# A change to a kernel

A Trainium2 kernel in Tile. Each change is traced through the code before it is run; then its result is given, and at the end why.

## The kernel

This version passes the check below. Parts that the changes do not touch are left out, as marked.

~~~python
import heapq
from contextlib import ExitStack
import concourse.bass as bass
import concourse.tile as tile
from concourse import mybir
from concourse.masks import make_identity
from concourse._compat import with_exitstack
F32 = mybir.dt.float32
F32R = mybir.dt.float32r
BF16 = mybir.dt.bfloat16
I32 = mybir.dt.int32
I16 = mybir.dt.int16
AF = mybir.ActivationFunctionType
ALU = mybir.AluOpType
AX = mybir.AxisListType
ET = mybir.EngineType
PSUM = bass.MemoryType.PSUM
DRAM = bass.MemoryType.DRAM
SYNC = mybir.DependencyInfo(mybir.DependencyClass.Sync, mybir.DependencyReason.DATA)
ORDERED = {ET.Pool, ET.DVE, ET.PE, ET.Activation}
P = 128
EPS = 1e-5
S = 4
TB = S * P
G = 8
NA = 4
RAMP = (0, 8, 24, 52)
EARLY = [-94, 10, 40, 75, 125]
FRONT, SCALE, MIX, WEIGHTS = 43.0, 1 / 40, 17.5, 10.0
XIN = 3
DEEP = 3
ENTERS = ((-19.5, 1.0, 0.5), (-17.5, 1.0, 0.5), (-5.5, 0.5, 0.5), (2.0, 0.7, 0.6), (6.5, 0.8, 0.8))
COLLECTS = ((-21.0, 1.0), (-20.999, 1.0), (-20.8, 0.2), (-13.0, 1.8), (0.5, 1.0))
LEAD, B1S, B2S, W2S, SCH0 = 30.0, -20.0, -3.0, 1.5, 0.1
ENTER, AHEAD, PART, SCHED, ZRS = 12.5, 6.0, 1.1, 0.12, 5
FULL = True
HOT, SPL, UB = 0, 1, 4
RB = 4
RSQRT = float(0x5F3759DF)
LOW = -1e30
class Plan:
    def __init__(self):
        self.heap, self.n, self.now = [], 0, 0.0
    def at(self, t, f):
        heapq.heappush(self.heap, (t, self.n, f))
        self.n += 1
    def follow(self, g, t0, scale=1.0, then=None):
        def step():
            try:
                t = next(g)
            except StopIteration:
                if then:
                    then()
                return
            self.at(t0 + scale * t, step)
        self.at(t0, step)
    def sequence(self, items):
        items = list(items)
        def go(i):
            if i < len(items):
                t, scale, g = items[i]
                self.follow(g, max(t, self.now), scale, lambda: go(i + 1))
        self.at(items[0][0], lambda: go(0))
    def run(self, until):
        while self.heap and self.heap[0][0] < until:
            self.now, _, f = heapq.heappop(self.heap)
            f()
class Turns:
    def __init__(self, n):
        self.n = n
    def take(self, t, k=1):
        while self.n < k:
            t += 0.5
            yield t
        self.n -= k
        return t
    def give(self, k=1):
        self.n += k
# ... lines 79 to 100 left out
):
    nc = tc.nc
    N, D = x.shape
    E = src.shape[0]
    NE, _, FF = W1.shape
    KC = D // P
    FC = FF // P
    H, HD = 8, D // 8
    NB = -(-N // TB)
    TE = E // P
    tail = E - TE * P
    NT = TE + (1 if tail else 0)
    NG = -(-NT // G)
    assert D == 2 * P and N % S == 0 and HD == 32
    def width(b):
        return min(TB, N - b * TB) // S
    def rows(t, b):
        w = width(b)
        return t[b * TB : b * TB + S * w, :].rearrange("(p s) d -> p s d", s=S)
    def row_bcast(v, n=None, off=0):
        n = n or v.shape[0]
        return bass.AP(tensor=v.tensor, offset=v.offset + off, ap=[[0, P], [1, n]])
    def f32(t):
        return t.bitcast(F32)
    def split(h, l, v):
        nc.scalar.copy(h, v)
        nc.vector.tensor_sub(l, v, f32(h))
    def products(ps, terms, first=True, last=True):
        for j, (a, b) in enumerate(terms):
            nc.tensor.matmul(
                ps, a, b, start=first and j == 0, stop=last and j == len(terms) - 1
            )
    dram = ctx.enter_context(tc.tile_pool(name="dram", bufs=1, space=DRAM))
    const = ctx.enter_context(tc.tile_pool(name="const", bufs=1))
    hw_d = dram.tile([N + P, D], F32, name="hw_d")
    acc_d = [dram.tile([N + P, D], F32, name=f"acc{a}_d") for a in range(NA)]
    mix_d = dram.tile([N, D], F32, name="mix_d")
    q_d = dram.tile([N, D], F32, name="q_d")
    ident = const.tile([P, P], F32, name="ident")
    make_identity(nc, ident)
    def rsqrt_steps(rs, ve, t, w):
        nc.vector.tensor_scalar(
            t[:w].bitcast(I32), ve[:w].bitcast(I32), 1, None, op0=ALU.arith_shift_right
        )
        yield
        nc.vector.tensor_scalar(
            rs[:w].bitcast(I32), t[:w].bitcast(I32), -1.0, RSQRT, op0=ALU.mult, op1=ALU.add
        )
        for _ in range(3):
            yield
            nc.vector.scalar_tensor_tensor(
                t[:w], rs[:w], -0.5, rs[:w], op0=ALU.mult, op1=ALU.mult
            )
            yield
            nc.vector.tensor_mul(t[:w], t[:w], ve[:w])
            yield
            nc.vector.scalar_tensor_tensor(
                rs[:w], t[:w], 1.5, rs[:w], op0=ALU.add, op1=ALU.mult
            )
    def layernorm_steps(pool, v, w):
        st = pool.tile([P, S, 6], F32, name="ln_st")
        mv = pool.tile([P, S, 2], F32, name="ln_mv")
# ... lines 163 to 169 left out
        ve = pool.tile([P, S], F32, name="ln_ve")
        nc.vector.tensor_scalar(ve[:w], mv[:w, :, 1], EPS, None, op0=ALU.add)
        yield
        rs = pool.tile([P, S], F32, name="ln_rs")
        t = pool.tile([P, S], F32, name="ln_t")
        yield from rsqrt_steps(rs, ve, t, w)
        for s in range(S):
            if s % 2 == 0:
                yield
            nc.vector.tensor_scalar(
                v[:w, s], v[:w, s], mv[:w, s, 0:1], rs[:w, s : s + 1],
                op0=ALU.subtract, op1=ALU.mult,
            )
    edge = ExitStack()
    ed = edge.enter_context(tc.tile_pool(name="ed", bufs=2, side="right"))
    pse = edge.enter_context(tc.tile_pool(name="pse", bufs=2, space=PSUM))
    mixing = ExitStack()
    mx = mixing.enter_context(tc.tile_pool(name="mx", bufs=1, side="right"))
    front = ExitStack()
    wts = front.enter_context(tc.tile_pool(name="wts", bufs=1))
    fr = front.enter_context(tc.tile_pool(name="fr", bufs=1))
    src_f = ed.tile([P, NG * G], F32, name="src_f", bufs=1)
    w_t = ed.tile([P, NG * G], F32, name="w_t", bufs=1)
    astray = ed.tile([P, TE // P + 2], F32, name="astray", bufs=1)
    nc.gpsimd.memset(astray, 0.0)
    def need(g):
        return min(NB, (G * P * g * N // E + P + P // 2) // TB + 1)
    xin = {}
    def load_x(b):
        xin[b] = fr.tile([P, S, D], F32, name="xin", bufs=XIN)
        nc.sync.dma_start(xin[b][: width(b)], rows(x, b))
    load_x(0)
    wg_raw = fr.tile([P, KC, D], F32, name="wraw", bufs=5)
    nc.scalar.dma_start(wg_raw, gnn_W.rearrange("(kc p) o -> p kc o", p=P))
    first_i = ed.tile([1, NG], I32, name="first_i", bufs=1)
    nc.sync.dma_start(
        first_i, bass.AP(tensor=dst.tensor, offset=dst.offset, ap=[[0, 1], [G * P, NG]])
    )
    assert N < 1 << 15
    EP = max(p for p in range(1, P + 1) if E % p == 0)
    ends_d = [dram.tile([E], I16, name=f"{v}16_d") for v in ("src", "dst")]
    wide = []
    for v in (src, dst):
        wide.append(fr.tile([EP, E // EP], I32, name="wide", bufs=2))
        nc.sync.dma_start(wide[-1], v.rearrange("(p e) -> p e", p=EP))
        if v is src:
            load_x(1)
    def narrow():
        for v, to in zip(wide, ends_d):
            n = fr.tile([EP, E // EP], I16, name="narrow", bufs=2)
            nc.vector.tensor_copy(n, v)
            nc.scalar.dma_start(to.rearrange("(p e) -> p e", p=EP), n)
    pts, pms = Turns(1), Turns(2)
    CH = P
    def load_table(j):
        t0 = j * CH
        n = min(CH, TE - t0)
        raw = []
        for a, (v, dt) in enumerate(((src, I32), (dst, I32), (edge_weight, F32))):
            r = ed.tile([CH, P], dt, name=f"raw{a}", bufs=1)
            nc.sync.dma_start(
                r[:n], v[t0 * P : (t0 + n) * P].rearrange("(t e) -> t e", e=P)
            )
            raw.append(r)
        return raw, t0, n
    def find_astray(rel, total=None):
        under = ed.tile([P, CH], F32, name="under", bufs=1)
        n, m = rel.shape
        nc.vector.tensor_scalar(under[:n, :m], rel, 0.0, None, op0=ALU.is_lt)
        nc.vector.scalar_tensor_tensor(
            rel, rel, float(P) - 0.5, under[:n, :m], op0=ALU.is_gt, op1=ALU.add,
            **({} if total is None else dict(accum_out=total)),
        )
    def table(j, raw, t0, n):
        g0 = t0 // G
        t = 0.0
        for a, to in enumerate((src_f, None, w_t)):
            f = raw[a]
            if a < 2:
                f = ed.tile([CH, P], F32, name="rawf", bufs=1)
                nc.vector.tensor_copy(f[:n], raw[a][:n])
            t = yield from pts.take(t)
            pt = pse.tile([P, TB], F32, name="pt", bufs=1)
            nc.tensor.transpose(pt[:, :n], f[:n], ident[:n, :n])
            t += 1
            yield t
            if a == 1:
                rel = ed.tile([P, CH], F32, name="rel", bufs=1)
                whole = n // G * G
                nc.vector.tensor_sub(
                    rel[:, :whole].rearrange("p (g k) -> p g k", k=G),
                    pt[:, :whole].rearrange("p (g k) -> p g k", k=G),
                    first_bc[:, g0 : g0 + whole // G].unsqueeze(2).to_broadcast(
                        [P, whole // G, G]
                    ),
                )
                if whole < n:
                    g = g0 + whole // G
                    nc.vector.tensor_sub(
                        rel[:, whole:n],
                        pt[:, whole:n],
                        first_bc[:, g : g + 1].to_broadcast([P, n - whole]),
                    )
                find_astray(rel[:, :n], astray[:, j : j + 1])
            else:
                nc.vector.tensor_copy(to[:, t0 : t0 + n], pt[:, :n])
            pts.give()
            t += 1
            yield t
# ... lines 279 to 281 left out
    tail_i = ed.tile([P, 2], I32, name="tail_i", bufs=1)
    tail_f = ed.tile([P, 2], F32, name="tail_f", bufs=1)
    for t in (src_f, w_t):
        nc.gpsimd.memset(t[:, TE:], 0.0)
    if tail:
        for a, v in enumerate((src, dst)):
            nc.sync.dma_start(
                tail_i[:tail, a : a + 1], v[TE * P :].rearrange("(p o) -> p o", o=1)
            )
        nc.sync.dma_start(
            w_t[:tail, TE : TE + 1], edge_weight[TE * P :].rearrange("(p o) -> p o", o=1)
        )
    whw = [wts.tile([P, KC, D], F32R, name=f"whw{i}") for i in range(2)]
    split(whw[0], whw[1], wg_raw)
    wk = [wts.tile([P, KC, D], F32R, name=f"wk{i}") for i in range(2)]
    wvT = wts.tile([P, KC, D], F32, name="wvT")
    wqT = [wts.tile([P, KC, D], F32R, name=f"wqT{i}") for i in range(2)]
    wpT = wts.tile([P, KC, D], F32, name="wpT")
    others = []
    for v, to in ((Wkv[:D], wk), (Wq, wqT), (Wkv[D:], wvT), (Wproj, wpT)):
        raw = fr.tile([P, KC, D], F32, name="wraw", bufs=5)
        nc.scalar.dma_start(raw, v.rearrange("(oc p) c -> p oc c", p=P))
        others.append((raw, to))
    def other_weights():
        t = 0.0
        for raw, to in others:
            for kc in range(KC):
                t = yield from pts.take(t)
                pt = pse.tile([P, TB], F32, name="pt", bufs=1)
                for oc in range(KC):
                    nc.tensor.transpose(
                        pt[:, oc * P : (oc + 1) * P], raw[:, oc, kc * P : (kc + 1) * P], ident
                    )
                if isinstance(to, list):
                    split(to[0][:, kc], to[1][:, kc], pt[:, :D])
                else:
                    nc.scalar.copy(to[:, kc], pt[:, :D])
                pts.give()
                t += 1
                yield t
    NP = max(p for p in range(1, P + 1) if N % p == 0)
    PIECES = N // NP // 4
    assert N == NP * PIECES * 4
    zero = fr.tile([P, 4, D], F32, name="zero")
    nc.gpsimd.memset(zero, 0.0)
    bias = fr.tile([P, 4, D], F32, name="bias")
    b_in = fr.tile([P, 2, D], F32, name="b_in")
    nc.scalar.dma_start(b_in[:, 0], row_bcast(gnn_b))
    nc.scalar.dma_start(b_in[:, 1], row_bcast(bproj))
    inits = []
    def init_acc(a):
        nc.sync.dma_start(acc_d[a][N:, :], zero[:, 0])
        for i in range(PIECES):
            def piece(t):
                r = t[:N, :].rearrange("(p r) d -> p r d", p=NP)
                return r[:, 4 * i : 4 * i + 4]
            of = piece(x) if a == 0 else (bias if a == 1 else zero)[:NP]
            ins = nc.sync.dma_start(piece(acc_d[a]), of).ins
            inits.append(ins)
            if len(inits) > DEEP:
                tc.add_manual_dep(ins, inits[-1 - DEEP].name, SYNC, reason="pace")
            yield i
    nc.sync.dma_start(hw_d[N:, :], zero[:, 0])
    first_f = ed.tile([1, NG], F32, name="first_f", bufs=1)
    cap = ed.tile([1, NG], F32, name="cap", bufs=1)
    first_bc = ed.tile([P, NG], F32, name="first_bc", bufs=1)
    row_of = ed.tile([P, NG], F32, name="row_of", bufs=1)
    upto = ed.tile([P, P], F32, name="upto", bufs=1)
    spare = ed.tile([P, 1], F32, name="spare", bufs=1)
    lane = const.tile([P, 1], F32, name="lane")
    one_col = const.tile([P, 1], F32, name="one_col")
    nc.gpsimd.memset(one_col, 1.0)
    def tables():
        g = 0
        while g < NG:
            e = g
            while e < NG and need(e) == need(g):
                e += 1
            nc.gpsimd.memset(cap[:, g:e], float(N if need(g) == NB else need(g) * TB - P))
            g = e
        nc.vector.tensor_tensor(first_f, first_i, cap, op=ALU.min)
        nc.vector.tensor_copy(first_i, first_f)
        one_row = ed.tile([1, P], F32, name="one_row", bufs=1)
        nc.gpsimd.memset(one_row, 1.0)
        pt = pse.tile([P, TB], F32, name="pt", bufs=1)
        nc.tensor.matmul(pt[:, :NG], one_row, first_f, start=True, stop=True)
        nc.vector.tensor_copy(first_bc, pt[:, :NG])
        lane_i = ed.tile([P, 1], I32, name="lane_i", bufs=1)
        nc.gpsimd.iota(lane_i, pattern=[[0, 1]], base=0, channel_multiplier=1)
        nc.vector.tensor_copy(lane, lane_i)
        nc.vector.tensor_scalar(row_of, first_bc, lane, None, op0=ALU.add)
        nc.gpsimd.memset(upto, 1.0)
        nc.gpsimd.affine_select(
            out=upto, in_=upto, compare_op=ALU.is_ge, fill=0.0, base=0,
            pattern=[[-1, P]], channel_multiplier=1,
        )
        spare_i = ed.tile([P, 1], I32, name="spare_i", bufs=1)
        nc.gpsimd.iota(spare_i, pattern=[[0, 1]], base=N, channel_multiplier=1)
        nc.vector.tensor_copy(spare, spare_i)
        for _ in table(0, *raw0):
            pass
        if tail:
            nc.vector.tensor_copy(tail_f[:tail], tail_i[:tail])
            nc.vector.tensor_copy(src_f[:tail, TE : TE + 1], tail_f[:tail, 0:1])
            nc.vector.tensor_sub(
                tail_f[:tail, 1:2], tail_f[:tail, 1:2], first_bc[:tail, NG - 1 : NG]
# ... lines 388 to 390 left out
    ksum_p = wts.tile([P, 2, D], F32, name="ksum_p")
    nc.gpsimd.memset(ksum_p, 0.0)
    pctx = pse.tile([P, KC, D], F32, name="pctx", bufs=1)
    normed, done = set(), [0]
    def norm_steps(b):
        t = 0.0
        while b not in xin:
            t += 0.5
            yield t
        for _ in layernorm_steps(fr, xin[b], width(b)):
            t += 0.5
            yield t
        normed.add(b)
    def front_steps(b):
        w = width(b)
        t = 0.0
        while b not in normed:
            t += 0.5
            yield t
        xb = xin.pop(b)
        xh = fr.tile([P, KC, TB], F32R, name="xh")
        xl = fr.tile([P, KC, TB], F32R, name="xl")
        for kc in range(KC):
            t = yield from pts.take(t)
            pt = pse.tile([P, TB], F32, name="pt", bufs=1)
            if w < P:
                nc.vector.memset(pt, 0.0)
            for s in range(S):
                nc.tensor.transpose(
                    pt[:, s * P : s * P + w], xb[:w, s, kc * P : (kc + 1) * P], ident[:w, :w]
                )
# ... lines 422 to 427 left out
        def product(s0, wt):
            ps = pse.tile([P, 2, D], F32, name="pm")
            for s in range(2):
                c = slice((s0 + s) * P, (s0 + s + 1) * P)
                products(
                    ps[:, s],
                    [
# ... lines 435 to 438 left out
                )
            return ps
        hwb = fr.tile([P, S, D], F32, name="hwb")
        for s0 in range(0, S, 2):
# ... lines 443 to 447 left out
            pms.give()
        ins = nc.sync.dma_start(rows(hw_d, b), hwb[:w]).ins
        tc.declare_no_dep(ins, group="window", reason="rows beyond the earlier windows")
        done[0] = b + 1
        if b == 0:
# ... lines 453 to 459 left out
        qb = fr.tile([P, S, D], F32, name="qb")
        queue = []
# ... lines 462 to 465 left out
        for i in range(len(queue) + 2):
# ... lines 467 to 469 left out
            if 0 <= i - 1 < len(queue):
                s0, wt = queue[i - 1]
                ps, ex = flow.pop(i - 1)
                if wt is wk:
                    to = fr.tile([P, 2, D], F32, name="kt")
# ... lines 475 to 481 left out
            if i < len(queue):
                ps = flow[i][0]
                ex = fr.tile([P, 2, D], F32, name="ex", bufs=2)
# ... lines 485 to 503 left out
    mixw = [mx.tile([P, KC, D], F32R, name=f"mixw{i}") for i in range(2)]
    ksum = mx.tile([P, D], F32, name="ksum")
    def contexts():
        t = 0.0
        t = yield from pms.take(t, 2)
        ones = fr.tile([P, P], F32, name="ones")
        nc.vector.memset(ones, 1.0)
        pk = pse.tile([P, D], F32, name="pm")
        for s in range(2):
            nc.tensor.matmul(pk, ones, ksum_p[:, s], start=s == 0, stop=s == 1)
        kx = fr.tile([P, KC, D], F32, name="kx")
# ... lines 515 to 518 left out
        pT = pse.tile([P, KC, KC, P], F32, name="pm")
# ... lines 520 to 524 left out
        kxT = fr.tile([P, KC, KC, P], F32, name="kxT")
# ... lines 526 to 528 left out
        pc = pse.tile([P, KC, P], F32, name="pm")
# ... lines 530 to 537 left out
        cs = fr.tile([P, KC, P], F32, name="cs")
# ... lines 539 to 544 left out
        pT = pse.tile([P, KC, P], F32, name="pm")
# ... lines 546 to 549 left out
        cT = fr.tile([P, KC, P], F32, name="cT")
# ... lines 551 to 553 left out
        pM = pse.tile([P, KC, D], F32, name="pm")
# ... lines 555 to 560 left out
    def mix_load(b):
        w = width(b)
        qb = mx.tile([P, S, D], F32, name="qin", bufs=2)
        nc.sync.dma_start(qb[:w], rows(q_d, b))
        return qb
    mixin = {}
    def mix_steps(b):
        w = width(b)
        qb = mixin.pop(b)
        xb = mx.tile([P, S, D], F32, name="mb", bufs=2)
        t = 0.0
        den = mx.tile([P, S, H], F32, name="den")
        for s0 in range(0, S, 2):
            s2 = slice(s0, s0 + 2)
            qk = mx.tile([P, 2, D], F32, name="eq")
# ... lines 576 to 592 left out
        for s in range(S):
            q4 = qb[:w, s].rearrange("p (h d) -> p h d", h=H)
            nc.vector.tensor_mul(
                q4, q4, den[:w, s].unsqueeze(2).to_broadcast([w, H, HD])
            )
            t += 0.5
            yield t
        qh = mx.tile([P, KC, TB], F32R, name="qh")
        ql = mx.tile([P, KC, TB], F32R, name="ql")
        for kc in range(KC):
            t = yield from pts.take(t)
            pt = pse.tile([P, TB], F32, name="pt", bufs=1)
            if w < P:
                nc.vector.memset(pt, 0.0)
            for s in range(S):
                nc.tensor.transpose(
                    pt[:, s * P : s * P + w], qb[:w, s, kc * P : (kc + 1) * P], ident[:w, :w]
                )
# ... lines 611 to 616 left out
        for s0 in range(0, S, 2):
            t = yield from pms.take(t)
            po = pse.tile([P, 2, D], F32, name="pm")
            for s in range(2):
                c = slice((s0 + s) * P, (s0 + s + 1) * P)
                products(
                    po[:, s],
                    [
# ... lines 625 to 632 left out
            pms.give()
        nc.sync.dma_start(rows(mix_d, b), xb[:w])
    wins, sbcs, dbcs, hots, wregs = {}, {}, {}, {}, {}
    def group_load(g):
        assert done[0] >= need(g), (g, done[0], need(g))
        if g % RB == 0:
            m = min(RB, NG - g)
            _, rv = nc.values_load_multi_w_load_instructions(
                first_i[:, g : g + m], engines=[ET.SP], min_val=0, max_val=N,
                skip_runtime_bounds_check_because="dst is a node, and the windows end P beyond",
            )
            for i in range(m):
                wregs[g + i] = rv[i]
        raw = ed.tile([P, D], F32, name="win")
        ins = nc.sync.dma_start(raw, hw_d[bass.ds(wregs.pop(g), P), :]).ins
        tc.add_to_no_dep_group("window", ins)
        n = min(G * P, E - g * G * P)
        sb = ed.tile([P, G * P], I16, name="sbc", bufs=3)
        db = ed.tile([P, G * P], I16, name="dbc", bufs=3)
        if n < G * P:
            nc.gpsimd.memset(db, -1)
        nc.sync.dma_start(db[:, :n], row_bcast(ends_d[1], n, g * G * P))
        nc.sync.dma_start(sb[:, :n], row_bcast(ends_d[0], n, g * G * P))
        wins[g], sbcs[g], dbcs[g] = raw, sb, db
    def group_split(g):
        h = ed.tile([P, D], F32R, name="winh")
        l = ed.tile([P, D], F32R, name="winl")
        split(h, l, wins[g])
        wins[g] = h, l
    def group_hot(g):
        hot = ed.tile([P, G * P], F32R, name="hot")
        nc.vector.tensor_scalar(
            hot, dbcs.pop(g), row_of[:, g : g + 1], None, op0=ALU.is_equal
        )
        hots[g] = hot
    def parts_of(t):
        return tail if t == TE else P
    equal, us, vs, idxs, cnts = {}, {}, {}, {}, {}
    def prepare(t):
        n = parts_of(t)
        eq = ed.tile([P, P], F32, name="eqm", bufs=10)
        k = t % G
        if t % 4 == 0:
            cnts[t // 4] = ed.tile([P, 4], F32, name="cnt", bufs=4)
            if t + 4 > TE:
                nc.vector.memset(cnts[t // 4], 0.0)
        nc.vector.scalar_tensor_tensor(
            eq[:n, :n], sbcs[t // G][:n, k * P : k * P + n], src_f[:n, t : t + 1],
            upto[:n, :n], op0=ALU.is_equal, op1=ALU.mult, accum_out=cnts[t // 4][:n, t % 4 : t % 4 + 1],
        )
        equal[t] = eq
    def index(q):
        t0, t1 = 4 * q, min(4 * q + 4, NT)
        m = t1 - t0
        to = ed.tile([P, 4], F32, name="to")
        idx = ed.tile([P, 4], I32, name="idx", bufs=4)
        nc.vector.tensor_scalar(
            to[:, :m], src_f[:, t0:t1], -1.0, spare, op0=ALU.mult, op1=ALU.add
        )
        nc.vector.scalar_tensor_tensor(
            to[:, :m], cnts.pop(q)[:, :m], 1.5, to[:, :m], op0=ALU.is_gt, op1=ALU.mult
        )
        nc.vector.tensor_add(idx[:, :m], to[:, :m], src_f[:, t0:t1])
        idxs[q] = idx
    def pair(t2):
        return [t for t in (2 * t2, 2 * t2 + 1) if t < NT]
    def make_U(t2):
        pu = pse.tile([P, 2, D], F32, name="pu")
        for t in pair(t2):
            g = t // G
            e = slice(t % G * P, t % G * P + P)
            products(pu[:, t % 2], [(hots[g][:, e], wins[g][i]) for i in range(2)])
        us[t2] = pu
    def weigh(t2):
        pu = us[t2]
        u = ed.tile([P, 2, D], F32, name="uw", bufs=3)
        for t in pair(t2):
            nc.scalar.activation(u[:, t % 2], pu[:, t % 2], AF.Copy, scale=w_t[:, t : t + 1])
        us[t2] = u
    def make_V(t2):
        pv = pse.tile([P, 2, D], F32, name="pv")
        u = us.pop(t2)
        for t in pair(t2):
            n = parts_of(t)
            nc.tensor.matmul(
                pv[:n, t % 2], equal.pop(t)[:n, :n], u[:n, t % 2], start=True, stop=True
            )
        vs[t2] = pv
    def scatter(t2):
        u = ed.tile([P, 2, D], F32, name="u", bufs=UB)
        pv = vs.pop(t2)
        ts = pair(t2)
        n = min(parts_of(t) for t in ts)
        if n == P:
            nc.scalar.copy(u[:, : len(ts)], pv[:, : len(ts)])
        else:
            for t in ts:
                nc.scalar.copy(u[: parts_of(t), t % 2], pv[: parts_of(t), t % 2])
        for t in ts:
            n = parts_of(t)
            nc.gpsimd.indirect_dma_start(
                out=acc_d[acc_of(t)],
                out_offset=bass.IndirectOffsetOnAxis(
                    ap=idxs[t // 4][:n, t % 4 : t % 4 + 1], axis=0
                ),
                in_=u[:n, t % 2],
                in_offset=None,
                compute_op=ALU.add,
            )
    def acc_of(t):
        return t % sum(t >= r for r in RAMP)
    plan = Plan()
    kv_ready = []
    def other():
        nc.vector.tensor_add(
            bias, *(b_in[:, i : i + 1].to_broadcast([P, 4, D]) for i in range(2))
        )
        yield from other_weights()
        kv_ready.append(1)
    NTAB = -(-TE // CH)
    CAP = N + P
    R = D + 1 + NE
    ZR = D + 16
    NO_TOKEN = 1 << 20
    NMAX = 64
    xs_d = dram.tile([NE * CAP + P, R], F32, name="xs_d")
    wgs = const.tile([P, KC, NE], F32, name="wgs")
    gb = const.tile([P, 2, NE], F32, name="gb")
    behind = const.tile([P, NE], F32, name="behind")
    below = const.tile([1, NE, NE], F32, name="below")
    ones = const.tile([P, P], BF16, name="ones")
    tri = const.tile([P, P], BF16, name="tri")
    tok0 = const.tile([P, S], I32, name="tok0")
    first = const.tile([P, NE], F32, name="first")
    base = const.tile([P, NE], F32, name="base")
    took = const.tile([1, NE], F32, name="took")
    slot = const.tile([1, NMAX], F32, name="slot")
    padrow = const.tile([P, R], F32, name="padrow")
    dot = const.tile([1, 1], F32, name="dot")
    def ffn_constants():
        nc.sync.dma_start(wgs, Wg.rearrange("(kc p) e -> p kc e", p=P))
        nc.sync.dma_start(gb[:, 0], row_bcast(bg))
        nc.sync.dma_start(gb[:, 1], row_bcast(gbias))
        nc.vector.tensor_add(gb[:, 0], gb[:, 0], gb[:, 1])
        def ramp(to, pattern, base):
            i = const.tile(list(to.shape), I32, name="ramp_" + to.name)
            nc.gpsimd.iota(i, pattern=pattern, base=base, channel_multiplier=0)
            nc.vector.tensor_copy(to, i)
        ramp(behind, [[-1, NE]], NE)
        ramp(first, [[CAP, NE]], 0)
        ramp(slot, [[1, NMAX]], 0)
        nc.gpsimd.memset(below, 1.0)
        nc.gpsimd.affine_select(
            out=below, in_=below, compare_op=ALU.is_ge, fill=0.0, base=0,
            pattern=[[1, NE], [-1, NE]], channel_multiplier=0,
        )
        nc.gpsimd.memset(ones, 1.0)
        nc.gpsimd.affine_select(
            out=tri, in_=ones, compare_op=ALU.is_gt, fill=0.0, base=0,
            pattern=[[1, P]], channel_multiplier=-1,
        )
        nc.gpsimd.iota(tok0, pattern=[[1, S]], base=0, channel_multiplier=S)
        nc.vector.tensor_copy(base, first)
        nc.vector.memset(took, 0.0)
        nc.gpsimd.memset(padrow, 0.0)
        nc.gpsimd.memset(padrow[:, D : D + 1].bitcast(I32), NO_TOKEN)
        nc.sync.dma_start(xs_d[NE * CAP :, :], padrow)
    weights = {}
    def early_weights():
        front.close()
        fw = ctx.enter_context(tc.tile_pool(name="fw", bufs=1))
        for n in ("w1h", "w1l"):
            weights[n] = fw.tile([P, NE, KC, FF], F32R, name=n)
        weights["w2h"] = fw.tile([P, NE, FC, D], F32R, name="w2h")
        t = 0.0
        for e in range(NE):
            for W, n in ((W1, "w1"), (W2, "w2")):
                v = mx.tile([P, 2, KC * FF // 2], F32, name="stage", bufs=2)
                nc.sync.dma_start(
                    v.rearrange("p a f -> p (a f)"), W[e].rearrange("(kc p) f -> p kc f", p=P)
                )
                h, l = (
                    n + i in weights
                    and weights[n + i][:, e].rearrange("p k f -> p (k f)").rearrange(
                        "p (a f) -> p a f", a=2
                    )
                    for i in "hl"
                )
                for i in range(2):
                    t += 1
                    yield t + 2
                    if l is False:
                        nc.scalar.copy(h[:, i], v[:, i])
                    else:
                        split(h[:, i], l[:, i], v[:, i])
        weights["early"] = True
    after_mix = ExitStack()
    zrs = []
    def more_weights():
# ... lines 832 to 836 left out
        early = ctx.enter_context(tc.tile_pool(name="early", bufs=1))
        stage = after_mix.enter_context(tc.tile_pool(name="stage", bufs=2, side="right"))
        w2l = weights["w2l"] = early.tile([P, NE, FC, D], F32R, name="w2l")
        for b in range(2):
            zrs.append(early.tile([P, S, ZR], F32, name=f"zr{b}"))
# ... lines 842 to 846 left out
        for i in range(len(turn) + 1):
            if i < len(turn):
                e, k = turn[i]
                v = vs[i] = stage.tile([P, D], F32, name="stage")
# ... lines 851 to 860 left out
        t0 = RAMP[a - 1] - 4
        plan.follow(init_acc(a), t0, (RAMP[a] - 4 - t0) / PIECES)
    plan.follow(other(), -84.0, 0.5)
    def start(b):
        if b < len(EARLY):
            return EARLY[b]
        return EARLY[-1] + FRONT * (b + 1 - len(EARLY))
    def scale(b):
        return SCALE * (start(b + 1) - start(b)) if b else 1.0
# ... lines 870 to 874 left out
    for j in range(1, NTAB):
        t0 = CH * j - 60.0
        def go(j=j, t0=t0):
            g = table(j, *load_table(j))
            plan.follow(g, t0 + 4.0, 2.0)
        plan.at(t0, go)
    MIXS = start(NB - 1) + FRONT + 8
    plan.follow(contexts(), MIXS, 1.0, lambda: plan.follow(early_weights(), plan.now, WEIGHTS))
    for b in range(NB):
        def pre(b=b):
            mixin[b] = mix_load(b)
# ... lines 886 to 891 left out
    total_i = const.tile([1, 1], I32, name="total_i")
    def count_astray():
        some = ed.tile([P, 1], F32, name="some", bufs=1)
        nc.vector.tensor_reduce(some, astray, axis=AX.X, op=ALU.add)
        pt = pse.tile([P, TB], F32, name="pt", bufs=1)
        nc.tensor.matmul(pt[:1, :1], some, one_col, start=True, stop=True)
        nc.vector.tensor_copy(total_i, pt[:1, :1])
    plan.at(NT - 20.0, count_astray)
    NPAIR = -(-NT // 2)
    with tc.manual_schedule(engines=ORDERED):
# ... lines 902 to 904 left out
        for p in range(-2, NPAIR + 2):
            now = 2 * p
            def run(f):
                if p >= 0:
                    plan.run(now + f)
            run(0.0)
            if p + 2 < NPAIR:
                for t in pair(p + 2):
                    prepare(t)
            if p >= 0 and p % 4 == 0 and p // 4 + 2 < NG:
                group_load(p // 4 + 2)
            if 0 <= p + 1 < NPAIR:
# ... lines 917 to 924 left out
            if 0 <= p - 2 < NPAIR:
                scatter(p - 2)
            if p + 2 < NPAIR and (p % 2 == 1 or p + 2 == NPAIR - 1):
                index((p + 2) // 2)
            if p >= 0 and p % 4 == SPL and p // 4 + 1 < NG:
                group_split(p // 4 + 1)
            if p >= 0 and p % 4 == HOT and p // 4 + 1 < NG:
                group_hot(p // 4 + 1)
        plan.run(1e9)
    def astray_tile(off, g, n):
        sc = ed.tile([P, 3], I32, name="ends")
        for a, v in enumerate((src, dst)):
            nc.sync.dma_start(
                sc[:n, a : a + 1], v[bass.ds(off, n)].rearrange("(p o) -> p o", o=1)
            )
        wc = ed.tile([P, 1], F32, name="weight")
        nc.sync.dma_start(wc[:n], edge_weight[bass.ds(off, n)].rearrange("(p o) -> p o", o=1))
        ef = ed.tile([P, 3], F32, name="ends_f")
        nc.vector.tensor_copy(ef[:n, :2], sc[:n, :2])
        nc.vector.tensor_sub(ef[:n, 2:], ef[:n, 1:2], first_bc[:n, bass.ds(g, 1)])
        find_astray(ef[:n, 2:])
        nc.vector.tensor_mul(wc[:n], wc[:n], ef[:n, 2:])
        rows_of = ed.tile([P, 2, D], F32, name="uw", bufs=3)
        nc.gpsimd.indirect_dma_start(
            out=rows_of[:n, 0],
            out_offset=None,
            in_=hw_d,
            in_offset=bass.IndirectOffsetOnAxis(ap=sc[:n, 1:2], axis=0),
        )
        nc.vector.tensor_scalar(rows_of[:n, 1], rows_of[:n, 0], wc[:n], None, op0=ALU.mult)
        pt = pse.tile([P, TB], F32, name="pt", bufs=1)
        nc.tensor.transpose(pt[:, :n], ef[:n, 0:1].to_broadcast([n, P]), ident[:n, :n])
        eq = ed.tile([P, P], F32, name="eqm", bufs=10)
        cn = ed.tile([P, 4], F32, name="cnt", bufs=4)
        nc.vector.scalar_tensor_tensor(
            eq[:n, :n], pt[:n, :n], ef[:n, 0:1], upto[:n, :n],
            op0=ALU.is_equal, op1=ALU.mult, accum_out=cn[:n, 0:1],
        )
        to = ed.tile([P, 4], F32, name="to")
        nc.vector.tensor_scalar(
            to[:n, :1], ef[:n, 0:1], -1.0, spare[:n], op0=ALU.mult, op1=ALU.add
        )
        nc.vector.scalar_tensor_tensor(
            to[:n, :1], cn[:n, :1], 1.5, to[:n, :1], op0=ALU.is_gt, op1=ALU.mult
        )
        nc.vector.tensor_add(sc[:n, 2:], to[:n, :1], ef[:n, 0:1])
        pv = pse.tile([P, 2, D], F32, name="pv")
        nc.tensor.matmul(pv[:n, 0], eq[:n, :n], rows_of[:n, 1], start=True, stop=True)
        u = ed.tile([P, 2, D], F32, name="u", bufs=UB)
        nc.scalar.copy(u[:n, 0], pv[:n, 0])
        nc.gpsimd.indirect_dma_start(
            out=acc_d[0],
            out_offset=bass.IndirectOffsetOnAxis(ap=sc[:n, 2:], axis=0),
            in_=u[:n, 0],
# ... lines 979 to 985 left out
    with tc.If(many > 0):
        with tc.For_i(0, NG - 1, 1) as g:
            for k in range(G):
                astray_tile(g * (G * P) + k * P, g, P)
        for t in range((NG - 1) * G, NT):
            astray_tile(t * P, NG - 1, parts_of(t))
    after_mix.close()
    edge.close()
    fl = ctx.enter_context(tc.tile_pool(name="fl", bufs=1))
    b1s = fl.tile([P, NE, FF], F32, name="b1s")
    b2s = fl.tile([P, NE, D], F32, name="b2s")
    fe = ctx.enter_context(tc.tile_pool(name="fe", bufs=2))
    ft = ctx.enter_context(tc.tile_pool(name="ft", bufs=2))
    psp = ctx.enter_context(tc.tile_pool(name="psp", bufs=2, space=PSUM))
    w1h, w1l, w2h, w2l = (weights[n] for n in ("w1h", "w1l", "w2h", "w2l"))
    zrs += [fe.tile([P, S, ZR], F32, name=f"zr{b}", bufs=1) for b in range(2, ZRS)]
    def bias(v, to, pool, name):
        b_in = pool.tile([P, to.shape[2]], F32, name=name, bufs=1)
        nc.scalar.dma_start(b_in[:NE], v)
        for e in range(NE):
            yield e
            pb = psp.tile([P, FF], F32, name="ph")
            pb = pb[:, : to.shape[2]]
            nc.tensor.matmul(
                pb, ident[:NE, e : e + 1].to_broadcast([NE, P]), b_in[:NE],
                start=True, stop=True,
            )
            nc.scalar.copy(to[:, e], pb)
    plan = Plan()
    groups = {}
    def members(*k):
        return groups.setdefault(k, [])
    loaded, counts, pls = {}, {}, {}
    def add_part(zr, a, b):
        spacer()
        nc.gpsimd.dma_start(
            zr[: width(b), :, :D], rows(acc_d[a], b), accum_op=ALU.add
        )
    def collect(b):
        w = width(b)
        ring = (0, 1, 4, 2, 3)
        zr = loaded[b] = zrs[ring[b % ZRS]]
        if b >= 2:
            nc.sync.dma_start(zr[:w, :, :D], rows(mix_d, b))
            for a in range(NA):
                yield (a + 1) * PART
                add_part(zr, a, b)
            return
        other = zrs[b + 2]
        half = NA // 2
        nc.sync.dma_start(other[:w, :, :D], rows(acc_d[half], b))
        for a in range(half):
            yield 0.2 * a
            add_part(zr, a, b)
            if half + 1 + a < NA:
                yield 0.2 * a + 0.1
                add_part(other, half + 1 + a, b)
        for s in range(0, S, 2):
            yield 0.5
            s2 = slice(s, s + 2)
            nc.vector.tensor_add(zr[:w, s2, :D], zr[:w, s2, :D], other[:w, s2, :D])
    def spacer():
        nc.gpsimd.memset(dot, 0.0)
    def scatter_rows(c, rows_of, idx):
        spacer()
        ins = nc.gpsimd.indirect_dma_start(
            out=xs_d,
            out_offset=bass.IndirectOffsetOnAxis(ap=idx, axis=0),
            in_=rows_of,
            in_offset=None,
        ).ins
        for g in ("rows", "tiles"):
            tc.declare_no_dep(ins, group=g, reason="rows of their own")
        tc.add_to_no_dep_group("rows", ins)
        members("rows", c).append(ins)
    def enter(b, c):
# ... lines 1062 to 1065 left out
        ins = nc.sync.dma_start(rows(out, b), xb[:w]).ins
        tc.declare_no_dep(ins, group="add", reason="rows of tokens that no earlier tile has")
# ... lines 1068 to 1074 left out
        if b == 0 or b >= 2:
            pls[0] = psp.tile([P, 2, S * NE], F32, name="pl", bufs=1)
        pl = pls[0][:, b % 2]
        zTs = {}
        def logits(s0):
            for s in range(2):
                for kc in range(KC):
                    nc.tensor.matmul(
                        pl[:w, (s0 + s) * NE : (s0 + s + 1) * NE],
                        zTs[s0][:, kc, s * w : (s + 1) * w],
                        wgs[:, kc],
                        start=kc == 0,
                        stop=kc == KC - 1,
                    )
        for s0 in range(0, S, 2):
# ... lines 1090 to 1093 left out
            if b < 2:
                zTs[s0] = ft.tile([P, FF], F32, name="h").rearrange("p (k t) -> p k t", k=KC)
            else:
                zTs[s0] = fe.tile([P, KC, 2 * P], F32, name="zT", bufs=1)
            pt = psp.tile([P, KC, 2 * P], F32, name="pt")
# ... lines 1099 to 1111 left out
        lg = fe.tile([P, S, NE], F32, name="lg")
# ... lines 1113 to 1117 left out
        def spread(v):
            return v[:w].unsqueeze(2).to_broadcast([w, S, NE])
        rev = behind[:w].unsqueeze(1).to_broadcast([w, S, NE])
        v = fe.tile([P, 2, S], F32, name="v")
        oh = fe.tile([P, 2, S, NE], F32, name="oh")
        am = fe.tile([P, S], F32, name="am")
        cur = lg
        for k in range(2):
# ... lines 1126 to 1141 left out
            if k == 0:
                t += 0.25
                yield t
                cur = fe.tile([P, S, NE], F32, name="lg2")
# ... lines 1146 to 1150 left out
        M = fe.tile([P, S, NE], BF16, name="M")
        nc.vector.tensor_add(M[:w], oh[:w, 0], oh[:w, 1])
        dv = fe.tile([P, S], F32, name="dv")
# ... lines 1154 to 1157 left out
        pp = psp.tile([P, TB], F32, name="pt")
        before = pp[:, : S * NE].rearrange("p (s e) -> p s e", s=S)
# ... lines 1160 to 1171 left out
        wt = fe.tile([P, 2, S], F32, name="wt")
# ... lines 1173 to 1175 left out
        dest = fe.tile([P, S, NE], F32, name="dest")
# ... lines 1177 to 1183 left out
        if b + 1 == ends[c]:
            counts[c] = fe.tile([1, NE], F32, name="count", bufs=4)
            nc.vector.tensor_sub(counts[c], base[0:1], first[0:1])
            begin_schedule(c)
        sel = fe.tile([P, 2, S, NE], F32, name="sel")
# ... lines 1189 to 1194 left out
        to = fe.tile([P, 2, S], F32, name="to")
# ... lines 1196 to 1201 left out
        idx = fe.tile([P, 2, S], I32, name="idx", bufs=3)
# ... lines 1203 to 1213 left out
    def schedule(c, n, last):
        def new(name, shape=(1, NE), dt=F32):
            return fe.tile(list(shape), dt, name="sch_" + name, bufs=1)
        def bc(v, shape, axis):
            return v.unsqueeze(axis).to_broadcast(shape)
        cnt = counts.pop(c)
# ... lines 1220 to 1250 left out
        over = new("over", (1, n, NE))
# ... lines 1252 to 1255 left out
        ef = new("ef", (1, n))
        nc.vector.tensor_reduce(ef, over, axis=AX.X, op=ALU.add)
        tab = fe.tile([1, 2, n], I32, name="tab", bufs=6)
# ... lines 1259 to 1264 left out
        nc.vector.tensor_reduce(rw, over, axis=AX.X, op=ALU.add)
# ... lines 1266 to 1285 left out
    def fetch(q):
        c, tab, u, n = slots[q]
        assert c in entered, (c, q)
# ... lines 1289 to 1295 left out
        z = ft.tile([P, R], F32, name="z", bufs=3)
        ins = nc.sync.dma_start(z, xs_d[bass.ds(row_regs.pop((c, u)), P), :]).ins
        keep = [x for k in range(c + 1) for x in members("rows", k)]
        tc.declare_no_dep(ins, group="rows", keep=keep, reason="rows of later chunks")
        for x in members("rows", c):
            tc.add_manual_dep(ins, x.name, SYNC, reason="its rows")
        tc.add_to_no_dep_group("tiles", ins)
        live[q] = dict(z=z)
    def turn(q):
        d = live[q]
        z = d.pop("z")
        pt = psp.tile([P, TB], F32, name="pt")
# ... lines 1308 to 1311 left out
        d["zh"] = ft.tile([P, KC * P], F32R, name="zh")
        d["zl"] = ft.tile([P, KC * P], F32R, name="zl")
        split(d["zh"], d["zl"], pt[:, : KC * P])
        d["meta"] = ft.tile([P, 1 + NE], F32, name="meta", bufs=8)
        nc.vector.tensor_copy(d["meta"], z[:, D:R])
    def of(v, e):
        return v[:, bass.ds(e, 1)].rearrange("p a f -> p (a f)")
    def layer(ps, h, l, wh, wl, e, n):
        products(
            ps,
            [
                (a[:, k * P : (k + 1) * P], of(v[:, :, k], e))
                for k in range(n)
                for a, v in ((h, wh), (h, wl), (l, wh))
            ],
        )
    def layer1(q):
# ... lines 1329 to 1338 left out
        ph = psp.tile([P, FF], F32, name="ph")
        layer(ph, d["zh"], d["zl"], w1h, w1l, e, KC)
        d["h"] = ft.tile([P, FF], F32, name="h")
        nc.vector.tensor_add(d["h"], ph, of(b1s, e))
    def turn2(q):
        d = live[q]
        pT = psp.tile([P, FF], F32, name="pT")
# ... lines 1346 to 1349 left out
        d["hh"] = ft.tile([P, FF], F32R, name="hh")
        d["hl"] = ft.tile([P, FF], F32R, name="hl")
# ... lines 1352 to 1355 left out
    adds = []
    def layer2(q):
# ... lines 1358 to 1360 left out
        py = psp.tile([P, D], F32, name="py", bufs=1)
        layer(py, d["hh"], d["hl"], w2h, w2l, e, FC)
        y = ft.tile([P, D], F32, name="y", bufs=1)
        nc.vector.tensor_add(y, py, of(b2s, e))
        y2 = ft.tile([P, D], F32, name="y2", bufs=3)
        nc.scalar.activation(y2, y, AF.Copy, scale=meta[:, bass.ds(e + 1, 1)])
        spacer()
        ins = nc.gpsimd.indirect_dma_start(
            out=out,
            out_offset=bass.IndirectOffsetOnAxis(ap=meta[:, 0:1].bitcast(I32), axis=0),
            in_=y2,
            in_offset=None,
            compute_op=ALU.add,
# ... lines 1374 to 1380 left out
        for x in members("init", c):
            tc.add_manual_dep(ins, x.name, SYNC, reason="its rows start as x")
        for x in adds[-2:]:
            tc.add_manual_dep(ins, x.name, SYNC, reason="adds to the same rows")
# ... lines 1385 to 1387 left out
    NC = len(ends)
# ... lines 1389 to 1400 left out
    def finished(b):
        c = chunk_of[b]
        unfinished[c] -= 1
        if unfinished[c]:
            return
        if c == NC - 1:
            pi = fl.tile([P, NE], I32, name="pad_i")
            nc.vector.tensor_scalar(pi, base, lane, None, op0=ALU.add)
            for e in range(NE):
                scatter_rows(c, padrow, pi[:, e : e + 1])
        entered.add(c)
    waiting = []
    def begin_schedule(c):
        waiting.append(c)
        if len(waiting) == 1:
            next_schedule()
    def next_schedule():
        c = waiting[0]
        n = upto_tile[c] - (upto_tile[c - 1] if c else 0)
        def done():
            waiting.pop(0)
            if waiting:
                next_schedule()
        if n:
            g = schedule(c, n, c == NC - 1)
            plan.follow(((SCHED if c else SCH0) * i for i, _ in enumerate(g, 1)), plan.now, 1.0, done)
        else:
            done()
    def begin(b):
        t0, sc, ss = ENTERS[b] if b < len(ENTERS) else (2 * S * b - LEAD, 1.0, 1.0)
        def when(t):
            return t0 + sc * min(t, ENTER) + ss * max(t - ENTER, 0.0)
# ... lines 1433 to 1436 left out
        def go():
            plan.follow(
                (when(t) - t0 for t in enter(b, chunk_of[b])), t0, 1.0, lambda: finished(b)
            )
# ... lines 1441 to 1445 left out
    NTILE = upto_tile[-1]
# ... lines 1447 to 1464 left out
_INS = [
# ... lines 1466 to 1469 left out
_OUTS = [((12500, 256), "float32")]
def kernel(**inputs):
# ... lines 1472 to 1478 left out
    for name in _INS:
        a = _np.ascontiguousarray(inputs[name])
        arrays[f"in_{name}_dram"] = a
        args.append(
            nc.dram_tensor(
# ... lines 1484 to 1486 left out
    for i, (shape, dtype) in enumerate(_OUTS):
        dt = _mybir.dt.from_np(_np.dtype(dtype))
        args.append(nc.dram_tensor(f"out_{i}_dram", shape, dt, kind="ExternalOutput").ap())
# ... lines 1490 to 1495 left out
~~~

## The check

Each version is built for the chip and then run in the instruction-level simulator with its race detector on. The run must end, and the outputs must be finite and agree with the reference within bounds. A version can fail by a data race, a semaphore race, a deadlock, NaN or inf, wrong values, a read of memory that it has not written, or a refusal by the build. The simulator fills memory that was never written with NaN and refuses most reads of bytes that still belong to an earlier tile. Tile gives a tile its slot at its first write; tiles of one tag take their slots in the order in which the code first writes them, while other ready work may be reordered; a deadlock over slots is found when the kernel is built. The race detector takes semaphore waits and drains, with what follows from them, as order. Queue order serves between TensorE's matmuls and transposes, except in the row-tile case below; on another engine it does not order a compute instruction's write after an earlier compute instruction's read, whatever the distance. It also counts as data races, when nothing orders them, two engines on one PSUM bank and 32-partition quadrant, reads included; two matmuls from different row tiles of one tiling mode into one bank and quadrant; and two Pool instructions in which different Q7 cores both read or both write the same 16 partitions, the cores being counted from each operand's start partition. A wait on an engine's compute instruction covers its earlier compute instructions. Most reads of SBUF or PSUM bytes last written under another tensor's name are refused, padding included.

## Change 1, to the kernel above

~~~diff
--- before.py
+++ after.py
@@ -24,7 +24,8 @@
 TB = S * P
 G = 8
 NA = 4
-RAMP = (0, 8, 24, 52)
+RAMP = (0, 16, 60, 108)
+PAIRED = 112
 EARLY = [-94, 10, 40, 75, 125]
 FRONT, SCALE, MIX, WEIGHTS = 43.0, 1 / 40, 17.5, 10.0
 XIN = 3
@@ -667,20 +668,32 @@
         hots[g] = hot
     def parts_of(t):
         return tail if t == TE else P
+    paired = min(PAIRED, NT // 4 * 4)
+    assert paired % 4 == 0
+    cross = mx.tile([P, S, D], F32, name="qin", bufs=2)
+    both, adds_to = {}, {}
     equal, us, vs, idxs, cnts = {}, {}, {}, {}, {}
     def prepare(t):
         n = parts_of(t)
         eq = ed.tile([P, P], F32, name="eqm", bufs=10)
         k = t % G
         if t % 4 == 0:
-            cnts[t // 4] = ed.tile([P, 4], F32, name="cnt", bufs=4)
-            if t + 4 > TE:
+            cnts[t // 4] = ed.tile([P, 2, 4], F32, name="cnt", bufs=4)
+            if t + 4 > TE or t < paired:
                 nc.vector.memset(cnts[t // 4], 0.0)
+        cnt = cnts[t // 4][:n, :, t % 4 : t % 4 + 1]
         nc.vector.scalar_tensor_tensor(
             eq[:n, :n], sbcs[t // G][:n, k * P : k * P + n], src_f[:n, t : t + 1],
-            upto[:n, :n], op0=ALU.is_equal, op1=ALU.mult, accum_out=cnts[t // 4][:n, t % 4 : t % 4 + 1],
+            upto[:n, :n], op0=ALU.is_equal, op1=ALU.mult, accum_out=cnt[:, 0],
         )
         equal[t] = eq
+        if t < paired and t % 2:
+            p = t // 2 % (S * D // P)
+            both[t // 2] = cross.rearrange("p s d -> p (s d)")[:, p * P : (p + 1) * P]
+            nc.vector.scalar_tensor_tensor(
+                both[t // 2], sbcs[t // G][:, (k - 1) * P : k * P], src_f[:, t : t + 1],
+                one_col.to_broadcast([P, P]), op0=ALU.is_equal, op1=ALU.mult, accum_out=cnt[:, 1],
+            )
     def index(q):
         t0, t1 = 4 * q, min(4 * q + 4, NT)
         m = t1 - t0
@@ -689,8 +702,11 @@
         nc.vector.tensor_scalar(
             to[:, :m], src_f[:, t0:t1], -1.0, spare, op0=ALU.mult, op1=ALU.add
         )
+        cnt = cnts.pop(q)
+        if t0 < paired:
+            nc.vector.tensor_add(cnt[:, 0], cnt[:, 0], cnt[:, 1])
         nc.vector.scalar_tensor_tensor(
-            to[:, :m], cnts.pop(q)[:, :m], 1.5, to[:, :m], op0=ALU.is_gt, op1=ALU.mult
+            to[:, :m], cnt[:, 0, :m], 1.5, to[:, :m], op0=ALU.is_gt, op1=ALU.mult
         )
         nc.vector.tensor_add(idx[:, :m], to[:, :m], src_f[:, t0:t1])
         idxs[q] = idx
@@ -714,9 +730,10 @@
         u = us.pop(t2)
         for t in pair(t2):
             n = parts_of(t)
-            nc.tensor.matmul(
-                pv[:n, t % 2], equal.pop(t)[:n, :n], u[:n, t % 2], start=True, stop=True
-            )
+            terms = [(equal.pop(t)[:n, :n], u[:n, t % 2])]
+            if t < paired and t % 2 == 0:
+                terms.append((both.pop(t2), u[:, 1]))
+            products(pv[:n, t % 2], terms)
         vs[t2] = pv
     def scatter(t2):
         u = ed.tile([P, 2, D], F32, name="u", bufs=UB)
@@ -730,17 +747,30 @@
                 nc.scalar.copy(u[: parts_of(t), t % 2], pv[: parts_of(t), t % 2])
         for t in ts:
             n = parts_of(t)
-            nc.gpsimd.indirect_dma_start(
-                out=acc_d[acc_of(t)],
+            a = acc_of(t)
+            beside = t < paired and t % 2
+            if beside:
+                nc.gpsimd.memset(dot, 0.0)
+            ins = nc.gpsimd.indirect_dma_start(
+                out=acc_d[a],
                 out_offset=bass.IndirectOffsetOnAxis(
                     ap=idxs[t // 4][:n, t % 4 : t % 4 + 1], axis=0
                 ),
                 in_=u[:n, t % 2],
                 in_offset=None,
                 compute_op=ALU.add,
-            )
+            ).ins
+            if beside:
+                tc.declare_no_dep(ins, adds_to[a][0], reason="other rows than its pair's")
+                adds_to[a].append(ins)
+            else:
+                if len(adds_to.get(a, [])) == 2:
+                    for x in adds_to[a]:
+                        tc.add_manual_dep(ins, x.name, SYNC, reason="adds to the same rows")
+                adds_to[a] = [ins]
     def acc_of(t):
-        return t % sum(t >= r for r in RAMP)
+        n = sum(t >= r for r in RAMP)
+        return t // 2 % n if t < paired else t % n
     plan = Plan()
     kv_ready = []
     def other():
~~~

### Trace

1. The hunks, in order.
- Constants: `RAMP` becomes (0, 16, 60, 108), and `PAIRED = 112` is new. They feed `acc_of` and the pacing of `init_acc`.
- Before `prepare`: `paired`, a tile `cross` in pool `mx` under tag "qin" (bufs=2, shared with `mix_load`), and dicts `both`, `adds_to`.
- `prepare`: "cnt" grows to [P, 2, 4] and its memset also runs for t < paired. Odd t gets a second VectorE comparison into a 128-column slice of `cross`.
- `index`: adds `cnt[:, 1]` into `cnt[:, 0]` for t0 < paired.
- `make_V`: even t gets a second matmul into `pv[:n, 0]`.
- `scatter`: a GpSimd memset of `dot`, a dropped dependency between the pair's DMAs into `acc_d[a]`, and manual dependencies for the next add.
- `acc_of`: both tiles of a pair share an accumulator below `paired`.

2. Sizes. N = 12500, D = 256, NB = 25. E is not printed. With NT of at least 115, paired = 112, which covers pairs 0 to 55. If the tail tile is t = TE and TE ≥ 112, then `parts_of` gives 128 for every paired tile. `cross` has the shape of `qb`, so tag "qin" does not grow. "cnt" is 32 bytes per partition.

3. Does `cross` starve "qin" of slots? It is first written at `prepare(1)` (p = -2) and last read at `make_V(55)`, near time 110. `MIXS = start(24) + 43 + 8` = 125 + 43·20 + 51 = 1036. The planned times of `pre` are in lines left out, and they follow `MIXS` in the code. Loads from `q_d` also need `front_steps`. The first `qb` takes the second slot, and the next takes the slot that `cross` releases after its last read. No cycle forms in the printed lines.

4. Is a slice of `cross` overwritten before it is read? There are S·D/P = 8 slices, and pair t2 uses slice t2 % 8. `prepare` for pair t2 runs at p = t2 − 2. The `make_V` call is in left-out lines 917 to 924, and it must precede `scatter(t2)` at p = t2 + 2 because `vs.pop(t2)` needs it. Slice 0 is read by p = 2 and rewritten for pair 8 at p = 6. Pair 55 uses slice 7, last used by pair 47 and read by p = 49, and its write comes at p = 53. Each rewrite follows the read in program order on one tracked tile, so Tile adds the wait. Every slice read is fully written, [128, 128].

5. Orientation of the matmul. `both[p, j]` = (src of even edge j == src of odd edge p). As the stationary operand, out[j] = Σ_p both[p, j]·u_odd[p]. So every even edge j receives all odd rows with the same source. `eq[p, j]` with `upto` (p ≥ j) gives the first occurrence j the sum of all its even duplicates, and `cnt[p, 0]` = 1 only for that first occurrence. The first even occurrence therefore carries both tiles' totals. Later even duplicates go to spare rows.

6. Counts in `index`. For odd t, `cnt[:, 1]` is the number of even edges with the same source. An odd first occurrence with a match has 1 + m ≥ 2 > 1.5 and is sent to `spare`. One with no match has a count of 1 and adds its own sum. For even t, column `cnt[:, 1, t % 4]` is never accumulated into, and `if t + 4 > TE or t < paired: nc.vector.memset(...)` has zeroed it. `index(q)` runs at p = 2q − 1, after `prepare` of pair 2q + 1 in the same trip. For t0 ≥ 112 only `cnt[:, 0, :m]` is read, so the unwritten half stays untouched. The real rows come out right.

7. PSUM. `pv` is [P, 2, 256] fp32, one bank. Even t issues start=True and then start=False into columns 0 to 255. Odd t issues start=True into columns 256 to 511 after that group has closed. By the Trainium skill, "PSUM — Partial Sum Buffer", the later start clears bits and not data, so the finished sum survives. `u[:, 1]` is written by `weigh` before `make_V`. Both operands are fp32 in SBUF.

8. `dot`. It is bound later in the function but before the main loop calls `scatter`. It is only written, on one partition, and Tile tracks these writes.

9. `acc_of` by hand. For t = 0 to 15, n = 1 and a = 0. For t = 16, 17, 8 % 2 = 0, and for t = 18, 19, a = 1. For t = 60, 30 % 3 = 0. For t = 108, 54 % 4 = 2, and for t = 110, a = 3. At t = 112, a = 0. All thresholds are even, so both tiles of a pair share a. `init_acc(a)` is spread from RAMP[a−1] − 4 to RAMP[a] − 4, which ends at 12, 56 and 104, ahead of first use at `scatter`.

10. Order between pairs. Even t sets `adds_to[a] = [even]`, and odd t appends itself. The next non-beside add to a waits on both through `add_manual_dep`. For a = 0: pair 0 gives [0, 1], tile 2 waits on 0 and 1, and tile 3 drops only its edge to tile 2. Tile 3 has no manual edge to tiles 0 and 1. Whether Tile's tracking gives it an edge to tile 0, when its last recorded writer was tile 2, is builder behaviour that is not printed. Both are issued from the Pool queue, and tile 2's semaphore wait sits on that sequencer ahead of tile 3's issue. That plausibly covers it.

11. Are the pair's rows really disjoint? Real rows are, by step 6. The spare rows are `spare` = N + p in both tiles, since `index` computes `to = spare − src` with the same `spare` for every column. An even duplicate at lane p adds into row N + p. An odd edge at lane p that is a duplicate, or that matches the even tile, also adds into row N + p of the same `acc_d[a]`. `tc.declare_no_dep(ins, adds_to[a][0], ...)` removes the only edge between these two DMAs, and the `dot` memset waits on no DMA completion. The Trainium skill, "DMA: Bandwidth & Descriptors", states that an accumulating DMA beside another access of the same bytes needs a wait on the earlier DMA's semaphore, and that the same queue is no substitute. A shared diverted lane is an unordered read-modify-write.

12. How often does a lane coincide? `dst` appears sorted (windows start at `first_i`), while the distribution of `src` is not printed. Take `src` uniform over 12500. An even tile has about 128²/2/12500 ≈ 0.65 diverted lanes, and an odd tile about 0.65 + 1.31 ≈ 2. The chance of a shared lane is about 0.65·2/128 ≈ 1% per pair, or about 45% over 56 pairs. If sources are local to their destinations, or skewed, both counts rise and a clash becomes near certain. The new machinery for cross-tile matches suits either case. The spare rows never reach the output, so values stay right either way.

13. Weighing. Slots, initialisation, PSUM and arithmetic close in steps 3 to 9. The open fault is step 11, two unordered accumulating DMAs onto row N + p. It depends on the data, at about 45% for uniform sources and higher otherwise. A detector that bounds indirect writes by the whole tensor would flag it on pair 0. The edge in step 10 adds a smaller risk of the same kind. Together these put a data race on `acc_d` slightly ahead of a pass.

Verdict before the run: it fails with a data race (chance of passing: 45 in 100).

### Result

The version failed with a data race.

~~~text
RaceCondition: Single-core race (core 0)
READ(acc0_d_61) without proper synchronization with prior op WRITE(acc0_d_61) that updates DMASW4_49 to 112, but this READ only waited on DMASW4_49 >= 96. Both are SDMA packets (numbered per (queue, engine) ring, over the whole run, in the order their producers registered them): prior is packet #52 on SWDGE queue 0 (qPoolDynamic) engine 15; current is packet #53 on SWDGE queue 0 (qPoolDynamic) engine 15: same ring (engine 15), but no packet from #52 up to (not including) #53 carries DMB, and a bit on the later packet itself orders nothing before it. Remedy: DMB on the earlier packet (or one be [cut]
Prior Instruction I-1861 :  PL DMACopy wait:S[Activation_49]>=126 out=[dt.float32@acc0_d_61_set:[[256, 12628], [1, 256]]] in=[dt.float32@u_1857_set:[[512, 128], [1, 256]], dt.int32@idx_1711_set:[[4, 128], [1, 1]], R[Pool_last_index_1859]] queue=qPoolDynamic mode=Copy oob_is_err=True cce_op=AluOpType.add single_packet=False ant_dge_precooked=False  update:S[DMASW4_49]+=16
Current Instruction I-1865 :  PL DMACopy out=[dt.float32@acc0_d_61_set:[[256, 12628], [1, 256]]] in=[dt.float32@u_1857_set+256:[[512, 128], [1, 256]], dt.int32@idx_1711_set+1:[[4, 128], [1, 1]], R[Pool_last_index_1863]] queue=qPoolDynamic mode=Copy oob_is_err=True cce_op=AluOpType.add single_packet=False ant_dge_precooked=False  update:S[DMASW5_49]+=16
~~~

## Trying a fix

Step 11 found it: I-1861 and I-1865 are a pair's adds, from `u_1857` and `u_1857` +256, both into `acc0_d_61`; I-1865 waited only for DMASW4_49 >= 96, not 112. Remedy text is cut. Odd tiles need spare rows of their own, keeping the dropped edge.

~~~diff
--- before.py
+++ after.py
@@ -135,5 +135,5 @@
     const = ctx.enter_context(tc.tile_pool(name="const", bufs=1))
     hw_d = dram.tile([N + P, D], F32, name="hw_d")
-    acc_d = [dram.tile([N + P, D], F32, name=f"acc{a}_d") for a in range(NA)]
+    acc_d = [dram.tile([N + 2 * P, D], F32, name=f"acc{a}_d") for a in range(NA)]
     mix_d = dram.tile([N, D], F32, name="mix_d")
     q_d = dram.tile([N, D], F32, name="q_d")
@@ -332,5 +332,7 @@
     inits = []
     def init_acc(a):
-        nc.sync.dma_start(acc_d[a][N:, :], zero[:, 0])
+        nc.sync.dma_start(
+            acc_d[a][N:, :].rearrange("(p r) d -> p r d", r=2), zero[:, :2]
+        )
         for i in range(PIECES):
             def piece(t):
@@ -349,5 +351,5 @@
     row_of = ed.tile([P, NG], F32, name="row_of", bufs=1)
     upto = ed.tile([P, P], F32, name="upto", bufs=1)
-    spare = ed.tile([P, 1], F32, name="spare", bufs=1)
+    spare = ed.tile([P, 2, 2], F32, name="spare", bufs=1)
     lane = const.tile([P, 1], F32, name="lane")
     one_col = const.tile([P, 1], F32, name="one_col")
@@ -377,6 +379,6 @@
             pattern=[[-1, P]], channel_multiplier=1,
         )
-        spare_i = ed.tile([P, 1], I32, name="spare_i", bufs=1)
-        nc.gpsimd.iota(spare_i, pattern=[[0, 1]], base=N, channel_multiplier=1)
+        spare_i = ed.tile([P, 2, 2], I32, name="spare_i", bufs=1)
+        nc.gpsimd.iota(spare_i, pattern=[[0, 2], [P, 2]], base=N, channel_multiplier=1)
         nc.vector.tensor_copy(spare, spare_i)
         for _ in table(0, *raw0):
@@ -700,6 +702,7 @@
         to = ed.tile([P, 4], F32, name="to")
         idx = ed.tile([P, 4], I32, name="idx", bufs=4)
-        nc.vector.tensor_scalar(
-            to[:, :m], src_f[:, t0:t1], -1.0, spare, op0=ALU.mult, op1=ALU.add
+        nc.vector.scalar_tensor_tensor(
+            to[:, :m], src_f[:, t0:t1], -1.0,
+            spare.rearrange("p a b -> p (a b)")[:, :m], op0=ALU.mult, op1=ALU.add,
         )
         cnt = cnts.pop(q)
@@ -993,5 +996,5 @@
         to = ed.tile([P, 4], F32, name="to")
         nc.vector.tensor_scalar(
-            to[:n, :1], ef[:n, 0:1], -1.0, spare[:n], op0=ALU.mult, op1=ALU.add
+            to[:n, :1], ef[:n, 0:1], -1.0, spare[:n, 0, 0:1], op0=ALU.mult, op1=ALU.add
         )
         nc.vector.scalar_tensor_tensor(
~~~

Even columns divert to N + p and odd ones to N + P + p, so a pair's adds share neither spare nor real rows. `init_acc` zeroes all 2P extra rows, and the wider `spare` stays within 32 bytes per partition. Remaining risks are a left-out use of `spare` in its old shape, the two-dimensional iota pattern, and a later race that this one hid. Tiles waiting on both adds of the previous pair still order the pairs, so a pass is likely. Chance of passing: 83 in 100.

The patched version passed the check.

The passing run bears out step 11: with odd tiles' spare rows apart, no race is reported although the `declare_no_dep` edge stays dropped. The patch cures the fault for the check (not run on a chip). It gives up no overlap or part of the change, only 128 more zeroed rows in each of four accumulators. The left-out use of `spare` feared in the forecast did not show. No hunk was tested alone.

## Why change 1 failed

The deciding rule is that of the Trainium skill, "DMA: Bandwidth & Descriptors": an accumulating DMA beside another access of the same bytes waits for the earlier one's semaphore, and sharing a ring is no substitute. The reason "other rows than its pair's" held for real rows only. Before the change, no dependency was dropped between adds to one accumulator, so equal spare rows did no harm. On a chip (not run) an add could be lost, but `rows(acc_d[a], b)` reads only rows below N.

On a chip. Only the checker objects to this; by the code and the pages no harm to the result on a chip follows (not run).

The trace in hindsight. Step 11 decided it. Step 13's 45% rested on step 12's guess of a uniform `src`, which the printed lines do not settle.

Two doubts are settled. The patched version leaves the pair's dropped dependency alone and passes, so the detector does not bound these indirect writes by the whole tensor, as step 13 allowed. Step 10's possibly missing edge from tile 3 to tiles 0 and 1 is likewise untouched and raised no report; that step rested on unprinted builder behaviour. Steps 3 and 4 rested partly on left-out lines.

To carry over. When a dependency between two accumulating indirect DMAs is dropped because their rows differ, check every value the index can take, including the spare rows that diverted lanes are sent to.
